# A change to a kernel

A Trainium2 kernel in raw Bass. Each change is traced through the code before it is run; then its result is given, and at the end why.

## The inputs

From the reference program:

~~~python
kernel_name = 'mk_seq_postln_d1_jaxref_r4_d4c86f'
_drawn_inputs = setup_inputs
def setup_inputs(seed: int=0):
    np.random.seed(seed)
    _w = jnp.asarray
    def _L0_attn_setup():
        import jax, jax.numpy as jnp
        import numpy as np
        B, T, D = (2, 512, 1024)
        H = 32
        HKV = 1
        HD = D // H
        key = jax.random.key(seed)
        ks = jax.random.split(key, 9)
        s = lambda fan_in: 1.0 / np.sqrt(fan_in)
        return {'x': jax.random.normal(ks[0], (B, T, D), dtype=jnp.float32), 'wq_w': jax.random.normal(ks[1], (H * HD, D), dtype=jnp.float32) * s(D), 'wq_b': jax.random.normal(ks[2], (H * HD,), dtype=jnp.float32) * 0.02, 'wk_w': jax.random.normal(ks[3], (HKV * HD, D), dtype=jnp.float32) * s(D), 'wk_b': jax.random.normal(ks[4], (HKV * HD,), dtype=jnp.float32) * 0.02, 'wv_w': jax.random.normal(ks[5], (HKV * HD, D), dtype=jnp.float32) * s(D), 'wv_b': jax.random.normal(ks[6], (HKV * HD,), dtype=jnp.float32) * 0.02, 'wo_w': jax.random.normal(ks[7], (D, H * HD), dtype=jnp.float32) * s(H * HD), 'wo_b': jax.random.normal(ks[8], (D,), dtype=jnp.float32) * 0.02}
    _L0_attn_in = _L0_attn_setup()
    def _L0_ffn_setup():
        import jax, jax.numpy as jnp
        import numpy as np
        FP8_MAX = 448.0
        EPS = 1e-12
        key = jax.random.key(seed)
        kx, kw = jax.random.split(key)
        x = jax.random.normal(kx, (8, 512, 1024), dtype=jnp.float32)
        weight = jax.random.normal(kw, (1024, 1024), dtype=jnp.float32) * 0.02
        return {'x': x, 'weight': weight}
    _L0_ffn_in = _L0_ffn_setup()
    _d = {'L0_attn_x': _L0_attn_in['x'], 'L0_attn_wq_w': _L0_attn_in['wq_w'], 'L0_attn_wq_b': _L0_attn_in['wq_b'], 'L0_attn_wk_w': _L0_attn_in['wk_w'], 'L0_attn_wk_b': _L0_attn_in['wk_b'], 'L0_attn_wv_w': _L0_attn_in['wv_w'], 'L0_attn_wv_b': _L0_attn_in['wv_b'], 'L0_attn_wo_w': _L0_attn_in['wo_w'], 'L0_attn_wo_b': _L0_attn_in['wo_b'], 'L0_ffn_weight': _L0_ffn_in['weight']}
    _x0 = _d['L0_attn_x']
    _d['L0_attn_x'] = jax.random.normal(jax.random.fold_in(jax.random.key(seed), 1), (2, 2048, 1024), dtype=_x0.dtype)
    del _x0
    return _d
def setup_inputs(seed=0):
    import zlib
    import numpy as np
    out = dict(_drawn_inputs(seed))
    spreads = {}
    factors = {'L0_attn_wq_b': 31.818, 'L0_attn_wk_b': 64.0, 'L0_attn_wo_b': 3.015}
    for name, (base, spread) in spreads.items():
        noise = np.random.default_rng([zlib.crc32(name.encode()), seed]).standard_normal(out[name].shape)
        drawn = base * np.exp(spread * noise) if base else spread * noise
        out[name] = jnp.asarray(drawn.astype(out[name].dtype))
    for name, factor in factors.items():
        out[name] = (out[name] * factor).astype(out[name].dtype)
    return out
~~~

## The kernel

This version passes the check below. Parts that the changes do not touch are left out, as marked.

~~~python
from contextlib import ExitStack
import concourse.bass as bass
from concourse import mybir
F32 = mybir.dt.float32
F32R = mybir.dt.float32r
BF16 = mybir.dt.bfloat16
I32 = mybir.dt.int32
ALU = mybir.AluOpType
ACT = mybir.ActivationFunctionType
AX = mybir.AxisListType
RMAX = bass.bass_isa.ReduceOp.max
P = 128
FP8_MAX = 448.0
SCALE_EPS = 1e-12
LN_EPS = 1e-5
EXP_SAFE = 60.0
MASKED = -3.0e38
def build(nc, x_t, x, w_qkv, b_qkv, w_o, b_o, w_f, out, B, T, H):
    D = x.shape[1]
    HD = D // H
    KT = D // P
    NB = 512
    TB = B * T // NB
    JB = T // NB
    QT = NB // P
    TT = T // P
    TILES = B * TT
    HG = P // HD
    G = H // HG
    MT = G + 1
    NH = D // 512
    SR = 3 * HD
    SM = SR + 2
    SCALE = float(HD) ** -0.5
    SAFE_NORMS = (EXP_SAFE / SCALE) ** 2
    SLOTS = QT
    TILES_KEPT = 4
    REPS = HD // HG
    FIXED = 4 + HG
    LN = 8
    LN2 = 6
    assert HG == 4 and NH == 2 and TB == KT and G == 2 * QT and JB % 2 == 0 and TT % 2 == 0 and TILES % 4 == 0
    q_hi_d = nc.dram_tensor("q_hi_d", (TB, H * HD, NB), F32).ap()
    q_lo_d = nc.dram_tensor("q_lo_d", (TB, H * HD, NB), F32).ap()
    max_d = nc.dram_tensor("max_d", (2, TB, H, NB), F32).ap()
    wf_sim_d = nc.dram_tensor("wf_sim_d", (P, KT, D), F32).ap()
    x1_d = nc.dram_tensor("x1_d", (TILES, P, D), F32).ap()
    x_tiles = x.rearrange("(n p) d -> n p d", p=P)
    out_tiles = out.rearrange("(n p) d -> n p d", p=P)
    ctx = ExitStack()
    def sem(name):
        return ctx.enter_context(nc.semaphore(name))
    with ctx:
        def sb(name, shape, dt=F32, stack=ctx):
            return stack.enter_context(nc.sbuf_tensor(name, shape, dt))
        ident = sb("ident", [P, P])
        amax_x = sb("amax_x", [P, TILES])
# ... lines 58 to 65 left out
        moments = sb("moments", [P, 2, 4])
# ... lines 67 to 76 left out
            bias = sb("bias", [P, MT], F32, s)
# ... lines 78 to 92 left out
        with ExitStack() as s:
# ... lines 94 to 100 left out
            s.enter_context(nc.sbuf_tensor("wo_stage_rest", [P, 2 * D - 2 * P], F32))
# ... lines 102 to 114 left out
            res = sb("res", [P, 2, D], F32, s)
            q_st = [t[:].rearrange("p h (c n) -> p (h c) n", n=P) for t in (q_st0, q_st1, q_st2)]
        with ExitStack() as s:
            wf_hi = sb("wf_hi", [P, KT, D], F32R, s)
            s.enter_context(nc.sbuf_tensor("bo_place", [P, D], F32))
            wf_lo = sb("wf_lo", [P, KT, D], F32R, s)
            s.enter_context(nc.sbuf_tensor("res_place", [P, D], F32))
# ... lines 122 to 129 left out
        bank = ctx.enter_context(nc.psum_tensor("bank", [P, 8, 512], F32))
        Y_BANK, DEN_BANK, KV_BANK = 7, 6, 6
# ... lines 132 to 179 left out
        pv_done = sem("pv_done")
        acc_done = sem("acc_done")
        den_done = sem("den_done")
        den_read = sem("den_read")
        spread_done = sem("spread_done")
        pv_moved = sem("pv_moved")
        att_ready = sem("att_ready")
        att_hi_cut = sem("att_hi_cut")
        att_cut = sem("att_cut")
        y_done = sem("y_done")
        y_read = sem("y_read")
        res_in = [sem("res_in0"), sem("res_in1")]
        ln1 = sem("ln1")
        x1_sent = [sem("x1_sent0"), sem("x1_sent1")]
        piece_in = sem("piece_in")
        piece_clip = sem("piece_clip")
        piece_sent = sem("piece_sent")
        wf_in = [sem(f"wf_in{k}") for k in range(KT)]
        scale_steps = sem("scale_steps")
        wf_hi_cut, wf_cut = sem("wf_hi_cut"), sem("wf_cut")
        g_all = sem("g_all")
        x1_in = [sem(f"x1_in{i}") for i in range(4)]
        sim_ready = sem("sim_ready")
        t_done = sem("t_done")
        t_hi = sem("t_hi")
        t_lo = sem("t_lo")
# ... lines 206 to 209 left out
        PAIR = 2 * (TT + 1)
        pairs = [(b, k) for b in range(B) for k in range(TT // 2)]
        tiles = [(b, i) for b, k in pairs for i in (TT - 1 - k, k)]
        groups = []
        for p in range(len(pairs)):
            a, c = 2 * p, 2 * p + 1
            if p < len(pairs) - 1:
                groups += [(a, 0), (c, 0), (a, 1), (c, 1)]
            else:
                groups += [(a, 0), (a, 1), (c, 0), (c, 1)]
        lengths = [tiles[q][1] + 1 for q, u in groups]
        begins = [sum(lengths[:n]) for n in range(len(groups))]
        steps = [(n, t) for n in range(len(groups)) for t in range(lengths[n])]
        STEPS = len(steps)
        SLOTS_OVER = 14
        den_at = []
        for n in range(len(groups)):
            at = begins[n] + lengths[n] + 1
            den_at.append(max(at, den_at[-1] + 4) if n else at)
        group_of_den = {at: n for n, at in enumerate(den_at)}
        group_of_end = {begins[n] + lengths[n] - 1: n for n in range(len(groups))}
        last_group = {q: n for n, (q, u) in enumerate(groups)}
        def places(q):
            p, second = divmod(q, 2)
            if p < len(pairs) - 2:
                names = (21, 24, 29, 30, 32, 37, 38, 40, 42) if second else (4, 7, 12, 13, 15, 20, 21, 23, 25)
                base = (p + 1) * PAIR
            elif p == len(pairs) - 2:
                names = (17, 20, 23, 24, 26, 29, 30, 32, 33) if second else (4, 7, 10, 11, 13, 16, 17, 19, 20)
                base = (p + 1) * PAIR
            else:
                names = (39, 40, 40, 41, 40, 40, 41, 42, 43) if second else (30, 33, 34, 35, 36, 37, 38, 39, 40)
                base = p * PAIR
            return [base + at for at in names]
        def at_place(name):
            return {places(q)[name]: q for q in range(TILES)}
        SPLIT, HALF0, HALF0_END, SUM0, HALF1, HALF1_END, SUM1, SCALE_ROW, LARGEST = range(9)
        split_at, sum0_at, sum1_at = at_place(SPLIT), at_place(SUM0), at_place(SUM1)
        scale_at, largest_at = at_place(SCALE_ROW), at_place(LARGEST)
        fillers = {}
        for q in range(TILES):
            at = places(q)
            for half, first, last in ((0, at[HALF0], at[HALF0_END]), (1, at[HALF1], at[HALF1_END])):
                for place in range(first, last + 1):
                    fillers.setdefault(place, []).append((q, half, place - first, last - first + 1))
        PIECE_EVERY, PIECE_CLIP = 6, 4
        def tile_row(q):
            return tiles[q][0] * TT + tiles[q][1]
        def key_tile(s):
            n, t = steps[s]
            b, i = tiles[groups[n][0]]
            return b * TT + (i if t == 0 else t - 1)
        def attended(n):
            q, u = groups[n]
            return flat(att[:, q % TILES_KEPT, u * HG:(u + 1) * HG])
        def y_bank(q, half):
            return DEN_BANK if q == TILES - 1 and half == 1 else Y_BANK
        def wait_apart(eng, semaphore, value):
            eng.wait_ge(semaphore, value)
            eng.sem_inc(passed, 1)
        def one(ap):
            return ap.rearrange("p a n -> p (a n)")
        def flat(ap):
            return ap.rearrange("p k n -> p (k n)")
        block = ctx.enter_context(nc.Block())
        @block.sync
        def _(sp):
            sp.dma_start(bias[:], b_qkv).then_inc(b_in, 16)
            def load_w(m):
                if m >= 2:
                    sp.wait_ge(w_cut, m - 1)
                sp.dma_start(w_stage[:, m % 2], w_qkv[:, m]).then_inc(w_in[m % 2], 16)
# ... lines 282 to 304 left out
            def part_of(n):
                q, u = groups[n]
                b, i = tiles[q]
                return b * JB + i // QT, slice(u * H // 2, (u + 1) * H // 2), slice(i % QT * P, (i % QT + 1) * P)
            def load_queries(n):
                tb, heads, cols = part_of(n)
                for rows, src in ((0, q_hi_h), (HD, q_lo_h), (2 * HD, q_hi_h)):
                    sp.dma_start(q_st[n % 3][rows:rows + HD].bitcast(F32), src[tb, :, heads, cols]).then_inc(q_in[n % 3], 16)
            def load_maxima(n):
                tb, heads, cols = part_of(n)
                sp.dma_start(q_st[n % 3][SR:SM].bitcast(F32), max_d[:, tb, heads, cols]).then_inc(q_in[n % 3], 16)
# ... lines 316 to 356 left out
            for s in range(STEPS + SLOTS_OVER):
# ... lines 358 to 364 left out
                if k < KT:
                    if place == 0:
                        if k >= 1:
                            sp.wait_ge(piece_sent, 16 * k)
                        sp.dma_start(piece[:], w_f[:, k]).then_inc(piece_in, 16)
                    if place == PIECE_CLIP + 1:
                        sp.wait_ge(piece_clip, 2 * k + 2)
                        sp.dma_start(wf_sim_d[:, k], piece[:]).then_inc(piece_sent, 16)
                if s in split_at:
                    q = split_at[s]
                    if q >= 2:
                        sp.wait_ge(x1_sent[q % 2], 16 * (q // 2))
                        sp.wait_ge(ln1, (q - 1) * LN)
                    sp.dma_start(res[:, q % 2], x_tiles[tile_row(q)]).then_inc(res_in[q % 2], 16)
                if s - 1 in scale_at:
                    q = scale_at[s - 1]
                    sp.wait_ge(ln1, q * LN + LN - 1)
                    sp.dma_start(x1_d[tile_row(q)], res[:, q % 2]).then_inc(x1_sent[q % 2], 16)
            sp.wait_ge(spread_done, len(groups))
            sp.wait_ge(piece_sent, 16 * KT)
            for k in range(KT):
                sp.dma_start(wf[:, k], wf_sim_d[:, k]).then_inc(wf_in[k], 16)
            sp.wait_ge(x1_sent[1], 16 * 4)
            for r in range(4):
                sp.dma_start(x1[:, r], x1_d[r]).then_inc(x1_in[r], 16)
            for i in range(2):
                sp.wait_ge(x1_sent[i], 16 * (TILES // 2))
            with sp.Fori(1, TILES // 4) as i:
                for r in range(4):
                    sp.wait_ge(f_read, i * 4 + r + 1)
                    sp.dma_start(x1[:, r], x1_d[bass.ds(i * 4 + r, 1)].rearrange("a p d -> p (a d)")).then_inc(x1_in[r], 16)
            for i in range(2):
                sp.wait_ge(y_sent[i], 16 * (TILES // 2 + 1))
        @block.gpsimd
        def _(pool):
# ... lines 400 to 420 left out
            nc.gpsimd.affine_select(out=spread[:].rearrange("p c (h d) -> p (c h) d", d=HD), in_=spread[:].rearrange("p c (h d) -> p (c h) d", d=HD),
                                    compare_op=ALU.not_equal, fill=1.0, base=0, pattern=[[-REPS, QT * HG], [0, HD]], channel_multiplier=1).then_inc(fixed, 1)
            def inverse_deviation(moments, done, before):
                wait_apart(pool, done, before + (NH + 1))
                nc.gpsimd.tensor_scalar(moments[:, 1:2], moments[:, 1:2], LN_EPS, None, ALU.add).then_inc(done, 1)
                wait_apart(pool, done, before + (NH + 2))
                nc.gpsimd.tensor_tensor(moments[:, 2:3], moments[:, 1:2], exponent[:], ALU.pow).then_inc(done, 1)
            def shift_of(moments, done, before):
                wait_apart(pool, done, before + (NH + 3))
                nc.gpsimd.tensor_scalar(moments[:, 3:4], moments[:, 0:1], moments[:, 2:3], -1.0, ALU.mult, ALU.mult).then_inc(done, 1)
            def cut_x(i, r):
                tb = i * 2 + r
                wait_apart(pool, qkv_done, tb * MT + MT)
                if r == 1:
                    pool.wait_ge(w_cut, MT)
                for half in range(2):
                    k = slice(half * KT // 2, (half + 1) * KT // 2)
                    u = tb * 2 + half
                    wait_apart(pool, xt_in, u * 16 + 16)
                    nc.gpsimd.tensor_copy(xt_hi[:, r, k], xt_raw[:, k]).then_inc(xt_hi_cut, 1)
                    pool.wait_ge(xt_hi_cut, u + 1)
                    nc.gpsimd.tensor_tensor(xt_lo[r][:, k], xt_raw[:, k], xt_hi[:, r, k].bitcast(F32), ALU.subtract).then_inc(xt_cut, 1)
# ... lines 443 to 457 left out
            nc.gpsimd.memset(share[:].bitcast(F32), 2.0 / P).then_inc(fixed, 1)
            for s in range(STEPS + SLOTS_OVER):
                if s < STEPS and steps[s][1] == 0:
                    for p in range(2):
                        pool.wait_ge(p_done, 2 * s + p + 3)
                        tri = prob[:, s % SLOTS, 2 * p:2 * p + 2].rearrange("p g (a n) -> p (g a) n", n=P)
                        nc.gpsimd.affine_select(out=tri, in_=tri, compare_op=ALU.is_ge, fill=0.0, base=0,
                                                pattern=[[0, 2 * HG], [1, P]], channel_multiplier=-1).then_inc(masked, 1)
                if s in split_at:
                    q = split_at[s]
                    pool.wait_ge(att_hi_cut, q + 1)
                    nc.gpsimd.tensor_tensor(att_lo[:], att[:, q % TILES_KEPT], att_hi[:].bitcast(F32), ALU.subtract).then_inc(att_cut, 1)
                if s in sum1_at:
                    q = sum1_at[s]
                    inverse_deviation(moments[:, q % 2], ln1, q * LN)
                    shift_of(moments[:, q % 2], ln1, q * LN)
            pool.wait_ge(scale_steps, 1)
            nc.gpsimd.partition_all_reduce(small[:, 9:10], small[:, 8:9], P, RMAX).then_inc(g_all, 1)
            pool.wait_ge(scale_steps, 4)
            pool.wait_ge(sim_ready, 2)
            def clip(i, r):
                n = i * 4 + r
                pool.wait_ge(x1_in[r % 4], i * 16 + 16 * (r // 4 + 1))
                wait_apart(pool, t_done, n + 1)
                nc.gpsimd.tensor_scalar(x_sim[:, r % 2], x1[:, r % 4], small[:, 14:15], FP8_MAX, ALU.mult, ALU.min).then_inc(sim_ready, 1)
                wait_apart(pool, sim_ready, n * 2 + 1)
                nc.gpsimd.tensor_scalar(x_sim[:, r % 2], x_sim[:, r % 2], -FP8_MAX, None, ALU.max).then_inc(sim_ready, 1)
            clip(0, 1)
            with pool.Fori(0, TILES // 4 - 1) as i:
# ... lines 487 to 495 left out
        def _(act):
# ... lines 497 to 513 left out
            def send(tb, m):
                act.wait_ge(lo_cut, tb * G + (m + 3))
                rows = slice(m * P, (m + 1) * P)
                act.dma_start(q_hi_d[bass.ds(tb, 1), rows].rearrange("a p n -> p (a n)"), part_hi[:, m % 2].bitcast(F32)).then_inc(part_sent[m % 2], 16)
                act.dma_start(q_lo_d[bass.ds(tb, 1), rows].rearrange("a p n -> p (a n)"), part_lo[:, m % 2].bitcast(F32)).then_inc(part_sent[m % 2], 16)
            def add_bias(tb, m, at):
                act.wait_ge(qkv_done, tb * MT + (at + 1 + 2 * MT))
                if m == G:
                    nc.scalar.activation(one(kv[:, bass.ds(tb, 1)]), bank[:, KV_BANK], ACT.Identity, bias=bias[:, m:m + 1]).then_inc(raw_ready, 1)
                else:
                    u = tb * G + m
                    act.wait_ge(lo_cut, u + 1)
                    nc.scalar.activation(raw[:, m % 2], bank[:, m % 2], ACT.Identity, bias=bias[:, m:m + 1]).then_inc(raw_ready, 1)
                    act.wait_ge(norm_done, u + 1)
                    nc.scalar.activation(sq[:, m % 2], bank[:, m % 2], ACT.Square, bias=bias[:, m:m + 1]).then_inc(sq_ready, 1)
            with act.Fori(0, TB - 1) as tb:
                for m in range(MT):
# ... lines 531 to 533 left out
            def square_keys(tb):
                act.wait_ge(centred, tb // JB + 1)
                if tb >= 2:
                    act.wait_ge(k_norm_done, tb - 1)
                nc.scalar.activation(k_square[0:HD, tb % 2], kv[0:HD, tb], ACT.Square).then_inc(k_sq, 1)
            def upper_wo(k):
                act.wait_ge(wo_in[k % 4], 16 * (k // 4 + 1))
                nc.scalar.activation(wo_hi[:, k], wo_stage[:, k % 4], ACT.Copy).then_inc(wo_hi_cut, 1)
# ... lines 542 to 554 left out
            with act.If(needed == 1):
                act.sem_inc(m_sent, 32 * JB)
                with act.Fori(0, B) as b:
                    with act.Fori(0, H) as h:
                        act.wait_ge(m_lo_cut, b * H + h + 2)
                        for c, part in ((0, max_hi), (1, max_lo)):
                            for j in range(JB):
                                act.dma_start(max_d[c].rearrange("t h (q p) -> (t h) q p", p=P)[bass.ds(b * (JB * H) + j * H + h, 1)].rearrange("a q p -> (a q) p"),
                                              part[j * QT:(j + 1) * QT].bitcast(F32)).then_inc(m_sent, 16)
            act.wait_ge(bo_in, 16)
            nc.scalar.activation(bo_parts[:], piece[:], ACT.Copy).then_inc(bo_cut, 1)
            for s in range(STEPS + SLOTS_OVER):
                if s < STEPS:
                    act.wait_ge(pv_done, s + 1)
                    act.wait_ge(acc_done, s + 1)
                    for p in range(2):
                        act.wait_ge(s_done, 2 * s + p + 2)
                        nc.scalar.activation(prob[:, s % SLOTS, 2 * p:2 * p + 2], bank[:, 2 * p:2 * p + 2], ACT.Exp, scale=SCALE).then_inc(p_done, 1)
                if s - 2 in group_of_end:
                    n = group_of_end[s - 2]
                    q = groups[n][0]
                    if n == 0:
                        for sent in part_sent:
                            act.wait_ge(sent, 32 * (TB * G // 2 + 1))
                    act.wait_ge(pv_done, s - 1 + SLOTS)
                    if q >= TILES_KEPT:
                        act.wait_ge(att_cut, q - TILES_KEPT + 1)
                    nc.scalar.activation(attended(n), bank[:, 4 + n % 2], ACT.Copy).then_inc(pv_moved, 1)
                if s in split_at:
                    q = split_at[s]
                    act.wait_ge(att_ready, last_group[q] + 3)
                    act.wait_ge(y_done, 2 * q)
                    nc.scalar.activation(att_hi[:], att[:, q % TILES_KEPT], ACT.Copy).then_inc(att_hi_cut, 1)
                if s in scale_at:
                    q = scale_at[s]
                    act.wait_ge(ln1, q * LN + LN - 2)
                    nc.scalar.activation(res[:, q % 2], res[:, q % 2], ACT.Identity, bias=moments[:, q % 2, 3:4], scale=moments[:, q % 2, 2:3]).then_inc(ln1, 1)
            act.wait_ge(y_done, 2 * TILES)
            for k in range(KT):
                act.wait_ge(wf_in[k], 16)
                nc.scalar.activation(wf_hi[:, k], wf[:, k], ACT.Copy).then_inc(wf_hi_cut, 1)
            def upper(r, n):
                act.wait_ge(t_done, n + 3)
                act.wait_ge(f_done, n + 1)
                nc.scalar.activation(xs_hi[:, r % 2].rearrange("p k n -> p (k n)"),
                                     bank[:, 2 * (r % 2):2 * (r % 2) + 2].rearrange("p k n -> p (k n)"), ACT.Copy).then_inc(t_hi, 1)
            def store(r, n):
                act.wait_ge(ln2, n * LN2 + 6)
                act.dma_start(out_tiles[bass.ds(n, 1)].rearrange("a p d -> p (a d)"), y2[:, r % 2]).then_inc(y_sent[r % 2], 16)
# ... lines 604 to 614 left out
        def _(dve):
            def moments_of(z, stats, moments, done, before):
                for h in range(NH):
                    nc.vector.bn_stats(stats[:, h], z[:, h * 512:(h + 1) * 512]).then_inc(done, 1)
                wait_apart(dve, done, before + NH)
                nc.vector.bn_aggr(moments[:, 0:2], stats[:]).then_inc(done, 1)
            def normalise(z, moments, done, before):
                dve.wait_ge(done, before + (NH + 3))
                nc.vector.tensor_scalar(z, z, moments[:, 0:1], moments[:, 2:3], ALU.subtract, ALU.mult).then_inc(done, 1)
            dve.sem_inc(wf_tile_read, 1)
            dve.sem_inc(norm_read, 2)
# ... lines 626 to 630 left out
            def lower_x(half):
                k = slice(half * KT // 2, (half + 1) * KT // 2)
                dve.wait_ge(xt_hi_cut, half + 1)
                nc.vector.tensor_tensor(xt_lo[0][:, k], xt_raw[:, k], xt_hi[:, 0, k].bitcast(F32), ALU.subtract).then_inc(xt_cut, 1)
# ... lines 635 to 642 left out
            def norm(tb, m):
                dve.wait_ge(norm_done, tb * G + (m + 3))
                nc.vector.reduce_max(norms[:, bass.ds(tb, 1), m:m + 1].rearrange("p a b -> p (a b)"), bank[:, 2 + m % 2], AX.X).then_inc(norm_read, 1)
            def cut_queries(tb, m, at):
                u = tb * G + m
                dve.wait_ge(raw_ready, tb * MT + (at + 3))
                dve.wait_ge(part_sent[m % 2], tb * (16 * G) + 32 * (m // 2 + 1))
                nc.vector.tensor_copy(part_hi[:, m % 2], raw[:, m % 2]).then_inc(hi_cut, 1)
                dve.wait_ge(hi_cut, u + 1)
                nc.vector.tensor_tensor(part_lo[:, m % 2], raw[:, m % 2], part_hi[:, m % 2].bitcast(F32), ALU.subtract).then_inc(lo_cut, 1)
                if m >= 1:
                    norm(tb, m - 1)
                if m == 1:
                    dve.wait_ge(wf_tile_in, tb * 16 + 16)
                    nc.vector.tensor_reduce(amax_w[:, bass.ds(tb, 1)], wf_tile[:], AX.X, ALU.max, apply_absolute_value=True).then_inc(wf_tile_read, 1)
            def sum_keys(tb, at):
                dve.wait_ge(raw_ready, tb * MT + (at + 3))
                nc.vector.reduce_sum(centre_part[0:SR, bass.ds(tb, 1)], one(kv[0:SR, bass.ds(tb, 1)]), AX.X).then_inc(k_summed, 1)
            with dve.Fori(0, TB - 1) as tb:
                for m in range(G):
# ... lines 663 to 665 left out
            def centre_keys(b):
                keys = kv[0:SR, b * JB:(b + 1) * JB]
                dve.wait_ge(k_summed, TB + 2 * b)
                nc.vector.reduce_sum(centre[0:SR, b:b + 1], centre_part[0:SR, b * JB:(b + 1) * JB], AX.X).then_inc(k_summed, 1)
                dve.wait_ge(k_summed, TB + 2 * b + 1)
                nc.vector.tensor_scalar(centre[0:SR, b:b + 1], centre[0:SR, b:b + 1], 1.0 / T, None, ALU.mult).then_inc(k_summed, 1)
                dve.wait_ge(k_summed, TB + 2 * b + 2)
                nc.vector.tensor_scalar(keys, keys, centre[0:SR, b:b + 1], None, ALU.subtract).then_inc(centred, 1)
            def lower_keys(pair):
                blocks = slice(2 * pair, 2 * pair + 2)
                dve.wait_ge(k_hi_cut, pair + 1)
                nc.vector.tensor_tensor(keys[2 * HD:SR, blocks], kv[2 * HD:SR, blocks], keys[2 * HD:SR, blocks].bitcast(F32), ALU.subtract).then_inc(k_lo_cut, 1)
            def key_norm(tb):
                dve.wait_ge(k_norm_done, tb + 1)
                nc.vector.reduce_max(norms[:, tb, G:MT], bank[:, 6 + tb % 2], AX.X).then_inc(k_norm_read, 1)
            def lower_wo(k):
                dve.wait_ge(wo_hi_cut, k + 1)
                nc.vector.tensor_tensor(wo_lo[:, k], wo_stage[:, k % 4], wo_hi[:, k].bitcast(F32), ALU.subtract).then_inc(wo_cut, 1)
# ... lines 684 to 703 left out
            dve.wait_ge(bound_steps, 1)
            nc.vector.tensor_reduce(small[:, 0:1], norms[:, :, 0:G], AX.XY, ALU.max).then_inc(bound_steps, 1)
            nc.vector.tensor_reduce(small[0:HD, 1:2], one(norms[0:HD, :, G:MT]), AX.X, ALU.max).then_inc(bound_steps, 1)
            nc.vector.tensor_reduce(small[:, 2:3], amax_w[:], AX.X, ALU.max).then_inc(bound_steps, 1)
            dve.wait_ge(bound_all, 1)
            nc.vector.tensor_tensor(small[:, 6:7], small[:, 3:4], small[:, 4:5], ALU.mult).then_inc(bound_steps, 1)
            dve.wait_ge(bound_steps, 5)
            nc.vector.tensor_scalar(flag[:], small[:, 6:7], SAFE_NORMS, None, ALU.is_gt).then_inc(flag_ready, 1)
            nc.vector.tensor_scalar(small[:, 13:14], small[:, 5:6], SCALE_EPS, None, ALU.max).then_inc(bound_steps, 1)
            dve.wait_ge(bound_steps, 6)
            nc.vector.reciprocal(small[:, 17:18], small[:, 13:14]).then_inc(bound_steps, 1)
# ... lines 715 to 720 left out
            with dve.If(needed == 1):
# ... lines 722 to 724 left out
                with dve.Fori(0, B) as b:
                    with dve.Fori(0, H) as h:
                        n = b * H + h
                        for q in range(TT):
                            scores = bank[:, 4 * (q % 2):4 * (q % 2) + 4].rearrange("p a n -> p (a n)")[:, 0:(q + 1) * P]
                            dve.wait_ge(m_s_done, n * TT + (q + 1))
                            nc.vector.reduce_max(row_max[:, q:q + 1], scores, AX.X).then_inc(m_s_read, 1)
                        dve.wait_ge(m_turned, n + 3)
                        dve.wait_ge(m_sent, n * (32 * JB) + 32 * JB)
                        nc.vector.tensor_copy(max_hi[:], bank[0:TT, 0, 0:P]).then_inc(m_hi_cut, 1)
                        dve.wait_ge(m_hi_cut, n + 1)
                        nc.vector.tensor_tensor(max_lo[:], bank[0:TT, 0, 0:P], max_hi[:].bitcast(F32), ALU.subtract).then_inc(m_lo_cut, 1)
            def invert(n):
                dve.wait_ge(den_done, n + 3)
                nc.vector.reciprocal(r_den[:], bank[:, DEN_BANK, 0:P]).then_inc(den_read, 1)
            def normalise_group(n):
                dve.wait_ge(spread_done, n + 1)
                dve.wait_ge(pv_moved, n + 3)
                nc.vector.tensor_tensor(attended(n), attended(n), bank[:, DEN_BANK], ALU.mult).then_inc(att_ready, 1)
            def add_residual(q, half):
                cols = slice(half * 512, (half + 1) * 512)
                dve.wait_ge(y_done, 2 * q + half + 1)
                dve.wait_ge(res_in[q % 2], 16 * (q // 2 + 1))
                nc.vector.tensor_tensor(res[:, q % 2, cols], bank[:, y_bank(q, half)], res[:, q % 2, cols], ALU.add).then_inc(y_read, 1)
            dve.wait_ge(bo_cut, 1)
            nc.vector.tensor_tensor(bo_parts[P // 2:P], piece[P // 2:P], bo_parts[P // 2:P].bitcast(F32), ALU.subtract).then_inc(bo_cut, 1)
            for s in range(STEPS + SLOTS_OVER):
                if s < STEPS:
# ... lines 753 to 755 left out
                        dve.wait_ge(den_done, n + 1)
                    if t == 0 and lengths[n] == 1:
                        dve.wait_ge(masked, 2 * n + 2)
                        nc.vector.tensor_copy(acc[:, n % 2], new).then_inc(acc_done, 1)
                    elif t == 1:
                        dve.wait_ge(masked, 2 * n + 2)
                        dve.wait_ge(p_done, 2 * s + 4)
                        nc.vector.tensor_tensor(acc[:, n % 2], prob[:, (s - 1) % SLOTS], new, ALU.add).then_inc(acc_done, 2)
                    elif t > 1:
                        dve.wait_ge(p_done, 2 * s + 4)
                        dve.wait_ge(acc_done, s + SLOTS)
                        nc.vector.tensor_tensor(acc[:, n % 2], acc[:, n % 2], new, ALU.add).then_inc(acc_done, 1)
                if s - 1 in group_of_den:
                    invert(group_of_den[s - 1])
                if s - 3 in group_of_den:
                    normalise_group(group_of_den[s - 3])
                k, place = divmod(s, PIECE_EVERY)
                if k < KT and place == PIECE_CLIP:
                    dve.wait_ge(piece_in, 16 * (k + 1))
                    nc.vector.tensor_scalar(piece[:], piece[:], small[:, 15:16], FP8_MAX, ALU.mult, ALU.min).then_inc(piece_clip, 1)
                    dve.wait_ge(piece_clip, 2 * k + 1)
                    nc.vector.tensor_scalar(piece[:], piece[:], -FP8_MAX, None, ALU.max).then_inc(piece_clip, 1)
                if s in sum0_at:
                    add_residual(sum0_at[s], 0)
                if s in sum1_at:
                    q = sum1_at[s]
                    add_residual(q, 1)
                    dve.wait_ge(y_read, 2 * q + 2)
                    moments_of(res[:, q % 2], stats[:, q % 2], moments[:, q % 2], ln1, q * LN)
                if s in largest_at:
                    q = largest_at[s]
                    dve.wait_ge(ln1, q * LN + LN - 1)
                    nc.vector.tensor_reduce(amax_x[:, q:q + 1], res[:, q % 2], AX.X, ALU.max, apply_absolute_value=True).then_inc(ln1, 1)
            dve.wait_ge(ln1, LN * TILES)
            nc.vector.tensor_reduce(small[:, 8:9], amax_x[:], AX.X, ALU.max).then_inc(scale_steps, 1)
            dve.wait_ge(g_all, 1)
            nc.vector.tensor_scalar(small[:, 12:13], small[:, 9:10], SCALE_EPS, None, ALU.max).then_inc(scale_steps, 1)
            dve.wait_ge(scale_steps, 2)
            nc.vector.reciprocal(small[:, 16:17], small[:, 12:13]).then_inc(scale_steps, 1)
            dve.wait_ge(scale_steps, 3)
            nc.vector.tensor_scalar(small[:, 14:15], small[:, 16:17], FP8_MAX, None, ALU.mult).then_inc(scale_steps, 1)
            dve.wait_ge(scale_steps, 4)
            dve.wait_ge(x1_in[0], 16)
            nc.vector.tensor_scalar(x_sim[:, 0], x1[:, 0], small[:, 14:15], FP8_MAX, ALU.mult, ALU.min).then_inc(sim_ready, 1)
            dve.wait_ge(sim_ready, 1)
            nc.vector.tensor_scalar(x_sim[:, 0], x_sim[:, 0], -FP8_MAX, None, ALU.max).then_inc(sim_ready, 1)
            nc.vector.tensor_tensor(small[:, 18:19], small[:, 14:15], small[:, 15:16], ALU.mult).then_inc(scale_steps, 1)
            dve.wait_ge(scale_steps, 5)
            nc.vector.reciprocal(small[:, 19:20], small[:, 18:19]).then_inc(scale_steps, 1)
            def lower_wf(k):
                dve.wait_ge(wf_hi_cut, k + 1)
                nc.vector.tensor_tensor(wf_lo[:, k], wf[:, k], wf_hi[:, k].bitcast(F32), ALU.subtract).then_inc(wf_cut, 1)
            def lower(r, n):
                dve.wait_ge(t_hi, n + 1)
                dve.wait_ge(f_done, n + 1)
                nc.vector.tensor_tensor(xs_lo[:, r % 2].rearrange("p k n -> p (k n)"),
                                        bank[:, 2 * (r % 2):2 * (r % 2) + 2].rearrange("p k n -> p (k n)"),
                                        xs_hi[:, r % 2].rearrange("p k n -> p (k n)").bitcast(F32), ALU.subtract).then_inc(t_lo, 1)
            def finish(i, r, n):
                s = r % 2
                z = y2[:, s]
                dve.wait_ge(f_done, n + 3)
                dve.wait_ge(y_sent[s], i * 32 + 16 * (r // 2 + 1))
                nc.vector.scalar_tensor_tensor(out=z, in0=bank[:, 4 + 2 * s:4 + 2 * s + NH].rearrange("p a n -> p (a n)"), scalar=small[:, 19:20],
                                               in1=x1[:, r], op0=ALU.mult, op1=ALU.add).then_inc(f_read, 1)
                dve.wait_ge(f_read, n + 5)
                moments_of(z, stats2[:, s], moments2[:, s], ln2, n * LN2)
                normalise(z, moments2[:, s], ln2, n * LN2)
# ... lines 824 to 838 left out
        def _(pe):
            THREE = ((0, 0), (1, 0), (0, 1))
# ... lines 841 to 848 left out
            def norm(tb, m):
                pe.wait_ge(sq_ready, tb * G + (m + 3))
                pe.wait_ge(norm_read, tb * G + (m + 1))
                nc.tensor.matmul(bank[:, 2 + m % 2], head_sum[:], sq[:, m % 2], start=True, stop=True).then_inc(norm_done, 1)
            def project(tb, r, m):
                pe.wait_ge(w_cut, m + 1)
# ... lines 855 to 859 left out
                for k in range(KT):
                    if k % (KT // 2) == 0:
                        pe.wait_ge(xt_cut, tb * 2 + (2 + k // (KT // 2) + 1))
                    for a, c in THREE:
                        last = nc.tensor.matmul(dst, (w_hi, w_lo)[a][:, m, k], (xt_hi[:, r], xt_lo[r])[c][:, k],
                                                start=(k == 0 and a == c == 0), stop=(k == KT - 1 and c == 1))
                last.then_inc(qkv_done, 1)
            def project_block(tb, r):
                for m in range(MT):
                    project(tb, r, m)
                    if m >= 1:
                        norm(tb, m - 1)
# ... lines 872 to 875 left out
            def turn_values():
                pe.wait_ge(raw_ready, (TB - 1) * MT + 3)
                for tt in range(TILES):
                    tb, q = tt // QT, tt % QT
                    last = nc.tensor.transpose(bank[:, 4 + tt // (TILES // 2), tt % (TILES // 2) * HD:(tt % (TILES // 2) + 1) * HD],
                                               kv[SR:P, tb, q * P:(q + 1) * P], ident[SR:P, SR:P])
                last.then_inc(v_turned, 1)
            def key_norm(tb):
                pe.wait_ge(k_sq, tb + 1)
                if tb >= 2:
                    pe.wait_ge(k_norm_read, tb - 1)
                nc.tensor.matmul(bank[:, 6 + tb % 2], head_sum[0:HD, :], k_square[0:HD, tb % 2], start=True, stop=True).then_inc(k_norm_done, 1)
# ... lines 888 to 900 left out
            with pe.If(needed == 1):
                pe.sem_inc(m_turned, 2)
                with pe.Fori(0, B) as b:
                    with pe.Fori(0, H // 2) as hp:
                        for r in range(2):
                            n = b * H + r + hp * 2
                            pe.wait_ge(m_q_in[r], b * (48 * H // 2) + hp * 48 + 48)
                            for q in range(TT):
# ... lines 909 to 912 left out
                                for c in range(q // 4 + 1):
# ... lines 914 to 917 left out
                                    if own:
                                        last = nc.tensor.matmul(dst[:, width - P:width], ident_bf[:], mask_bf[:], start=False, stop=True)
                                last.then_inc(m_s_done, 1)
                            pe.wait_ge(m_s_read, n * TT + (TT + 2))
                            nc.tensor.transpose(bank[0:TT, 0, 0:P], row_max[:], ident[:]).then_inc(m_turned, 1)
            pe.wait_ge(fixed, FIXED + 1)
            pe.wait_ge(k_lo_cut, TB // 2)
            pe.wait_ge(v_copied, 1)
            def half_projection(q, half, part, parts):
                todo = [(k, a, c) for k in range(KT) for a, c in THREE]
                cols = slice(half * 512, (half + 1) * 512)
                dst = bank[:, y_bank(q, half)]
                if part == 0:
                    pe.wait_ge(wo_cut, KT)
                    pe.wait_ge(bo_cut, 2)
                    pe.wait_ge(att_cut, q + 1)
                    if y_bank(q, half) == Y_BANK:
                        pe.wait_ge(y_read, 2 * q + half)
                    else:
                        pe.wait_ge(att_ready, len(groups) + 2)
                    nc.tensor.matmul(dst, share[:], bo_parts[:, cols], start=True, stop=False, skip_group_check=True)
                for at in range(len(todo) * part // parts, len(todo) * (part + 1) // parts):
                    k, a, c = todo[at]
                    last = nc.tensor.matmul(dst, (att_hi, att_lo)[a][:, k], (wo_hi, wo_lo)[c][:, k, cols],
                                            start=False, stop=(at == len(todo) - 1), skip_group_check=True)
                if part == parts - 1:
                    last.then_inc(y_done, 1)
            def scores(s):
                n, t = steps[s]
                if t == 0:
                    pe.wait_ge(q_in[n % 3], 64 * (n // 3 + 1))
                queries = q_st[n % 3].rearrange("p (a g) n -> p a g n", g=HG)
                k = key_tile(s)
                for p in range(2):
                    pe.wait_ge(p_done, 2 * s + p + 1)
                    for g in (2 * p, 2 * p + 1):
                        last = nc.tensor.matmul(bank[:, g].rearrange("p (a n) -> p a n", n=P), keys[:, k // QT, k % QT * P:(k % QT + 1) * P], queries[:, :, g], start=True, stop=True)
                    last.then_inc(s_done, 1)
            def weigh_values(s):
                n, t = steps[s]
                if t == 0:
                    pe.wait_ge(pv_moved, n + 1)
                    pe.wait_ge(masked, 2 * n + 2)
                pe.wait_ge(p_done, 2 * s + 4)
                k = key_tile(s)
                for g in range(HG):
                    last = nc.tensor.matmul(bank[g * HD:(g + 1) * HD, 4 + n % 2], v_t[:, k // QT, k % QT], prob[:, s % SLOTS, g],
                                            start=(t == 0), stop=(t == lengths[n] - 1), skip_group_check=True)
                last.then_inc(pv_done, 1)
            def denominators(n):
                pe.wait_ge(att_ready, n + 2)
                pe.wait_ge(acc_done, begins[n] + lengths[n] + SLOTS)
                for g in range(HG):
                    for c in range(QT):
                        last = nc.tensor.matmul(bank[c * HD:(c + 1) * HD, DEN_BANK, 0:P], head_col[:, g], acc[:, n % 2, g, c * P:(c + 1) * P],
                                                start=(g == 0), stop=(g == HG - 1), skip_group_check=True)
                last.then_inc(den_done, 1)
            def spread_out(n):
                pe.wait_ge(den_read, n + 1)
                for c in range(QT):
                    last = nc.tensor.matmul(bank[:, DEN_BANK, c * P:(c + 1) * P], spread[:, c], r_den[:], start=True, stop=True)
                last.then_inc(spread_done, 1)
            for s in range(-1, STEPS + SLOTS_OVER):
                if s + 1 < STEPS:
                    scores(s + 1)
                if 1 <= s <= STEPS:
                    weigh_values(s - 1)
                if s in group_of_den:
                    denominators(group_of_den[s])
                if s - 3 in group_of_den:
                    spread_out(group_of_den[s - 3])
                for q, half, part, parts in fillers.get(s, []):
                    half_projection(q, half, part, parts)
            def turn(r, n):
                pe.wait_ge(sim_ready, n * 2 + 2)
                pe.wait_ge(t_lo, n + 1)
                for k in range(KT):
                    last = nc.tensor.transpose(bank[:, 2 * (r % 2) + k // 4, (k % 4) * P:(k % 4 + 1) * P], x_sim[:, r % 2, k * P:(k + 1) * P], ident[:])
                last.then_inc(t_done, 1)
            def product(r, n):
                pe.wait_ge(t_lo, n + 3)
                pe.wait_ge(f_read, n + 3)
                for h in range(NH):
                    cols = slice(h * 512, (h + 1) * 512)
                    for k in range(KT):
                        pe.wait_ge(wf_cut, k + 1)
                        for a, c in THREE:
                            last = nc.tensor.matmul(bank[:, 4 + 2 * (r % 2) + h], (xs_hi, xs_lo)[a][:, r % 2, k], (wf_hi, wf_lo)[c][:, k, cols],
                                                    start=(k == 0 and a == c == 0), stop=(k == KT - 1 and c == 1))
                last.then_inc(f_done, 1)
            pe.wait_ge(y_read, 2 * TILES)
            turn(0, 0)
            with pe.Fori(0, TILES // 4 - 1) as i:
# ... lines 1011 to 1019 left out
HEADS = 32
def kernel(L0_attn_x, L0_attn_wq_w, L0_attn_wq_b, L0_attn_wk_w, L0_attn_wk_b, L0_attn_wv_w, L0_attn_wv_b,
# ... lines 1022 to 1026 left out
    B, T, D = x.shape
    kt = D // P
    def by_partition(w):
        return np.ascontiguousarray(w.reshape(kt, P, -1).transpose(1, 0, 2))
# ... lines 1031 to 1044 left out
    aps = {n: nc.dram_tensor(n, a.shape, mybir.dt.from_np(a.dtype), kind="ExternalInput").ap() for n, a in arrays.items()}
    out = nc.dram_tensor("out", (B * T, D), F32, kind="ExternalOutput").ap()
# ... lines 1047 to 1050 left out
~~~

## The check

Each version is built for the chip and then run in the instruction-level simulator with its race detector on. The run must end, and the outputs must be finite and agree with the reference within bounds. A version can fail by a data race, a semaphore race, a deadlock, NaN or inf, wrong values, a read of memory that it has not written, or a refusal by the build. The simulator fills memory that was never written with NaN and refuses most reads of bytes that still belong to an earlier tile. The race detector takes semaphore waits and drains, with what follows from them, as order. Queue order serves between TensorE's matmuls and transposes, except in the row-tile case below; on another engine it does not order a compute instruction's write after an earlier compute instruction's read, whatever the distance. It also counts as data races, when nothing orders them, two engines on one PSUM bank and 32-partition quadrant, reads included; two matmuls from different row tiles of one tiling mode into one bank and quadrant; and two Pool instructions in which different Q7 cores both read or both write the same 16 partitions, the cores being counted from each operand's start partition. A wait on an engine's compute instruction covers its earlier compute instructions. Most reads of SBUF or PSUM bytes last written under another tensor's name are refused, padding included.

## Change 1, to the kernel above

~~~diff
--- before.py
+++ after.py
@@ -221,37 +221,41 @@
         begins = [sum(lengths[:n]) for n in range(len(groups))]
         steps = [(n, t) for n in range(len(groups)) for t in range(lengths[n])]
         STEPS = len(steps)
-        SLOTS_OVER = 14
+        BATCHES = STEPS // 2
+        BATCHES_OVER = 5
+        SLOTS_OVER = 2 * BATCHES_OVER
         den_at = []
         for n in range(len(groups)):
-            at = begins[n] + lengths[n] + 1
-            den_at.append(max(at, den_at[-1] + 4) if n else at)
+            at = (begins[n] + lengths[n] + 2) // 2
+            den_at.append(max(at, den_at[-1] + 2) if n else at)
         group_of_den = {at: n for n, at in enumerate(den_at)}
-        group_of_end = {begins[n] + lengths[n] - 1: n for n in range(len(groups))}
+        moved_at = {}
+        for n in range(len(groups)):
+            moved_at.setdefault((begins[n] + lengths[n] - 1) // 2 * 2 + 3, []).append(n)
         last_group = {q: n for n, (q, u) in enumerate(groups)}
         def places(q):
             p, second = divmod(q, 2)
             if p < len(pairs) - 2:
-                names = (21, 24, 29, 30, 32, 37, 38, 40, 42) if second else (4, 7, 12, 13, 15, 20, 21, 23, 25)
+                names = (21, 24, 30, 30, 32, 38, 38, 39, 44, 45) if second else (4, 6, 12, 12, 14, 20, 20, 22, 27, 28)
                 base = (p + 1) * PAIR
             elif p == len(pairs) - 2:
-                names = (17, 20, 23, 24, 26, 29, 30, 32, 33) if second else (4, 7, 10, 11, 13, 16, 17, 19, 20)
+                names = (17, 20, 24, 24, 26, 30, 30, 31, 34, 35) if second else (4, 6, 10, 10, 12, 16, 16, 18, 22, 23)
                 base = (p + 1) * PAIR
             else:
-                names = (39, 40, 40, 41, 40, 40, 41, 42, 43) if second else (30, 33, 34, 35, 36, 37, 38, 39, 40)
+                names = (39, 40, 40, 40, 40, 40, 40, 40, 41, 42) if second else (31, 34, 34, 34, 36, 36, 36, 37, 40, 41)
                 base = p * PAIR
             return [base + at for at in names]
         def at_place(name):
             return {places(q)[name]: q for q in range(TILES)}
-        SPLIT, HALF0, HALF0_END, SUM0, HALF1, HALF1_END, SUM1, SCALE_ROW, LARGEST = range(9)
-        split_at, sum0_at, sum1_at = at_place(SPLIT), at_place(SUM0), at_place(SUM1)
+        SPLIT, HALF0, HALF0_END, SUM0, HALF1, HALF1_END, SUM1, DEVIATION, SCALE_ROW, LARGEST = range(10)
+        split_at, sum0_at, sum1_at, deviation_at = at_place(SPLIT), at_place(SUM0), at_place(SUM1), at_place(DEVIATION)
         scale_at, largest_at = at_place(SCALE_ROW), at_place(LARGEST)
         fillers = {}
         for q in range(TILES):
             at = places(q)
             for half, first, last in ((0, at[HALF0], at[HALF0_END]), (1, at[HALF1], at[HALF1_END])):
-                for place in range(first, last + 1):
-                    fillers.setdefault(place, []).append((q, half, place - first, last - first + 1))
+                for place in range(first // 2, last // 2 + 1):
+                    fillers.setdefault(place, []).append((q, half, place - first // 2, (last - first) // 2 + 1))
         PIECE_EVERY, PIECE_CLIP = 6, 4
         def tile_row(q):
             return tiles[q][0] * TT + tiles[q][1]
@@ -467,8 +471,8 @@
                     q = split_at[s]
                     pool.wait_ge(att_hi_cut, q + 1)
                     nc.gpsimd.tensor_tensor(att_lo[:], att[:, q % TILES_KEPT], att_hi[:].bitcast(F32), ALU.subtract).then_inc(att_cut, 1)
-                if s in sum1_at:
-                    q = sum1_at[s]
+                if s in deviation_at:
+                    q = deviation_at[s]
                     inverse_deviation(moments[:, q % 2], ln1, q * LN)
                     shift_of(moments[:, q % 2], ln1, q * LN)
             pool.wait_ge(scale_steps, 1)
@@ -570,13 +574,12 @@
                     for p in range(2):
                         act.wait_ge(s_done, 2 * s + p + 2)
                         nc.scalar.activation(prob[:, s % SLOTS, 2 * p:2 * p + 2], bank[:, 2 * p:2 * p + 2], ACT.Exp, scale=SCALE).then_inc(p_done, 1)
-                if s - 2 in group_of_end:
-                    n = group_of_end[s - 2]
+                for n in moved_at.get(s, []):
                     q = groups[n][0]
                     if n == 0:
                         for sent in part_sent:
                             act.wait_ge(sent, 32 * (TB * G // 2 + 1))
-                    act.wait_ge(pv_done, s - 1 + SLOTS)
+                    act.wait_ge(pv_done, begins[n] + lengths[n] + SLOTS)
                     if q >= TILES_KEPT:
                         act.wait_ge(att_cut, q - TILES_KEPT + 1)
                     nc.scalar.activation(attended(n), bank[:, 4 + n % 2], ACT.Copy).then_inc(pv_moved, 1)
@@ -765,10 +768,10 @@
                         dve.wait_ge(p_done, 2 * s + 4)
                         dve.wait_ge(acc_done, s + SLOTS)
                         nc.vector.tensor_tensor(acc[:, n % 2], acc[:, n % 2], new, ALU.add).then_inc(acc_done, 1)
-                if s - 1 in group_of_den:
-                    invert(group_of_den[s - 1])
-                if s - 3 in group_of_den:
-                    normalise_group(group_of_den[s - 3])
+                if s % 2 == 0 and s // 2 in group_of_den:
+                    invert(group_of_den[s // 2])
+                if s % 2 == 0 and s // 2 - 1 in group_of_den:
+                    normalise_group(group_of_den[s // 2 - 1])
                 k, place = divmod(s, PIECE_EVERY)
                 if k < KT and place == PIECE_CLIP:
                     dve.wait_ge(piece_in, 16 * (k + 1))
@@ -977,17 +980,24 @@
                 for c in range(QT):
                     last = nc.tensor.matmul(bank[:, DEN_BANK, c * P:(c + 1) * P], spread[:, c], r_den[:], start=True, stop=True)
                 last.then_inc(spread_done, 1)
-            for s in range(-1, STEPS + SLOTS_OVER):
-                if s + 1 < STEPS:
-                    scores(s + 1)
-                if 1 <= s <= STEPS:
-                    weigh_values(s - 1)
-                if s in group_of_den:
-                    denominators(group_of_den[s])
-                if s - 3 in group_of_den:
-                    spread_out(group_of_den[s - 3])
-                for q, half, part, parts in fillers.get(s, []):
+            def between(u):
+                if u in group_of_den:
+                    denominators(group_of_den[u])
+                if u - 1 in group_of_den:
+                    spread_out(group_of_den[u - 1])
+                for q, half, part, parts in fillers.get(u, []):
                     half_projection(q, half, part, parts)
+            for u in range(BATCHES):
+                scores(2 * u)
+                between(u)
+                scores(2 * u + 1)
+                if u >= 1:
+                    weigh_values(2 * u - 2)
+                    weigh_values(2 * u - 1)
+            weigh_values(STEPS - 2)
+            weigh_values(STEPS - 1)
+            for u in range(BATCHES, BATCHES + BATCHES_OVER):
+                between(u)
             def turn(r, n):
                 pe.wait_ge(sim_ready, n * 2 + 2)
                 pe.wait_ge(t_lo, n + 1)
~~~

### Trace

1. The hunks, in order.
- Tables: `SLOTS_OVER` 14 becomes 10. `den_at` counts batches of two steps, `moved_at` replaces `group_of_end`, and `places` gains `DEVIATION`. `fillers` is keyed by batch.
- Pool: `inverse_deviation`/`shift_of` move from `sum1_at` to `deviation_at` (`ln1`, `moments`).
- ACT: the move of banks 4/5 to `att` follows `moved_at`, and the `pv_done` value is written another way.
- DVE: `invert` runs at s = 2·den_at, `normalise_group` at 2·den_at + 2 (bank 6, `r_den`).
- PE: batches of scores(2u), between(u), scores(2u+1), then two `weigh_values`.

2. Constants. TT=16, TILES=32 and PAIR=34, with 16 pairs and 64 groups. STEPS=544 is even, so BATCHES=272. Pair 0 has lengths 16,1,16,1, and pair 15 has 9,9,8,8. The loops of the other engines reach s=553, and between(u) reaches u=276.

3. Can the score/exp/value pipeline stall? From the printed waits `p_done` is taken to start at 2, and `pv_done` and `acc_done` at 4. exp(2u) needs `pv_done` 2u+1, that is pv(2u-4), issued in batch u-1. exp(2u+1) needs pv(2u-3), also batch u-1. scores(2u+1) needs exp(2u), whose scores precede between(u). weigh(2u-2) and weigh(2u-1) use finished exps. At the end weigh(542) and weigh(543) follow batch 271. This closes.

4. The move of `att`. For an end step e, pv(e) sits in batch e//2+1, and the move is at ACT s = 2(e//2)+3. For e=15 and e=16 (pair 0) the moves are at s=17 and s=19. exp(17) needs only pv(13), then `act.wait_ge(pv_done, begins[n] + lengths[n] + SLOTS)` gives 20, which is pv(15), in batch 8 after scores(17). Where e=32 and e=33 both map to s=35, the list is in group order and the banks alternate. weigh of group n at t=0 needs `pv_moved` n+1, the group two back, whose move stands before the exp that the batch needs. The last move is s=545, below 554. `att_cut` q-3 belongs to a split one pair earlier. It closes.

5. Denominators in pair 0: group 0 has e=15, u=9; group 1 has e=16, at=9 pushed to 11; group 2 has e=32, u=17; group 3 has e=33, u=19. denominators(1) at u=11 needs normalise(0), at DVE s=20, which needs spread_out(0) in between(10). invert(0) at s=18 needs between(9), after scores(18). acc(18) needs exp(18), already fed. The lines that wait on `den_done` before `acc` is reused are partly left out. For group 2, den(0) in between(9) needs only acc(15), so the value n+1 does not block at s=17 or s=18. Group 63 has e=543 (offset 33 from 510): u offset 18, invert at offset 36, spread 19, normalise 38. It closes.

6. Tile places in the ordinary pairs. First tile: split 4, half 0 in batches 3 to 6, sum0 at 12, half 1 in batches 7 to 10, sum1 at 20, deviation 22, scale 27, largest 28. Second tile: split 21, batches 12 to 15, sum0 30, batches 16 to 19, sum1 38, deviation 39, scale 44, largest 45. The next split is at 38: ACT waits `y_done` 2q, given in between(19) after scores(38), and exp(38) stands before the split. Its `att_ready` comes from normalise at offset 36 at the latest. Its half 0 starts in batch 20. No two halves share a batch.

7. `ln1` in the ordinary pairs: does one tile end its eight increments before the next begins? Largest 28 precedes sum1 38, and largest 45 precedes the next sum1 at 54. `res` loading at split q waits for `ln1` (q-1)·8, which is tile q-2 complete, long met. Each count means one thing here.

8. The last two pairs all use base 510. q=28: sum1 16, largest 23. q=29: sum1 30, largest 35. q=30: split 31, sum0 34, sum1 36, deviation 37, scale 40, largest 41. q=31: split 39, both halves in batch offset 20, sum0 and sum1 at 40, deviation 40, scale 41, largest 42. So sum1 of tile 31 (s=550) comes on DVE before largest of tile 30 (s=551). Does any wait in sum1 need that increment?

9. Values of `ln1`. Tiles 0 to 29 leave 240. Tile 30: two `bn_stats` make 242, `bn_aggr` 243, Pool 244, 245 and 246. ACT at s=550 waits `q * LN + LN - 2` = 246 and makes 247. The eighth, from `amax_x`, belongs to DVE s=551.

10. DVE at s=550 runs `moments_of(..., ln1, q * LN)` with before=248. Two `bn_stats` add 2, then `wait_apart(dve, done, before + NH)` asks for 250. Available: 240 + 7 + 2 = 249. The missing increment is `nc.vector.tensor_reduce(amax_x[:, q:q + 1], ...)` of tile 30, behind this wait on the same queue.

11. Can another engine supply one? Pool's `inverse_deviation` for tile 31 first waits for 248+3=251. ACT's scale of tile 31 waits for 254. SP only waits on `ln1`. Nothing else increments it in the printed lines. DVE stays at 249 against 250.

12. Is s=550 reached? Half 1 of tile 31 uses bank 6 and waits `att_ready` 66, met by normalise(63) at DVE offset 38. Half 0 waits `y_read` 62, from sum1 of tile 30 at offset 36. `att_cut` 32 comes from the split at offset 39, whose `y_done` 62 is given in batch offset 18. So `y_done` reaches 64 and both sums run; `y_read` reaches 64.

13. A second effect: SP waits `ln1` 247 for the store of tile 30 at s=551. Before it, 246 is certain: the projection needs Pool's `att_cut` 32, after its three increments. The 247th could be ACT's scale or a `bn_stats` of tile 31, since nothing orders the two. This is a possible semaphore race. In time the scale precedes the 50 matmuls and two adds, so the count would normally come from ACT.

14. Weighing. The batch schedule, banks and moves hold. The swapped order at offsets 40 and 41 gives a wait short by one on every schedule. The ambiguous 247 is real but depends on how the detector treats it, so it ranks second. The forecast is a hang at DVE s=550.

Verdict before the run: it deadlocks (chance of passing: 4 in 100).

### Result

The version failed with a semaphore race.

~~~text
SemaphoreRace: DVE (I-8616) increments semaphore 173:ln1 from 247 to 248 and is not ordered after SP (I-717)'s wait for it >= 247, which can be met by Activation (I-5670) (incremented it to 247) and also by this update: on hardware the wait may pass after either.
~~~

## Trying a fix

Step 13 found this race, and steps 9 and 10 its source: SP waits `ln1` 247 for tile 30; Activation's scale supplies 247, while tile 31's first `bn_stats` makes 248. Tile 30's `LARGEST` must precede offset 40; `SCALE_ROW` must move with it. Earlier tiles keep that order.

~~~diff
--- before.py
+++ after.py
@@ -243,5 +243,5 @@
                 base = (p + 1) * PAIR
             else:
-                names = (39, 40, 40, 40, 40, 40, 40, 40, 41, 42) if second else (31, 34, 34, 34, 36, 36, 36, 37, 40, 41)
+                names = (39, 40, 40, 40, 40, 40, 40, 40, 41, 42) if second else (31, 34, 34, 34, 36, 36, 36, 37, 38, 39)
                 base = p * PAIR
             return [base + at for at in names]
~~~

Tile 30 now scales at offset 38, after Pool's three steps at 37. DVE waits for 247 at 39 and makes 248 before tile 31's `bn_stats`, so those increments follow the counted ones and the wait for 250 is met. The scale needs nothing from tile 31's split. No keys collide. The remaining risk is a fault in the left-out lines or the final phase that the stop concealed; it looks small. Chance of passing: 90 in 100.

The patched version passed the check.

The run confirms that the order of places carried the race, and it reached the end with no stop at the wait for 250; the patched version was not run on a chip. The patch cures the fault and keeps the batch schedule; it gives up two of the change's places for tile 30. "`LARGEST` must precede offset 40" is too strong: moving tile 31's `SUM1` later than 41, with its later places, would restore the order too. "`SCALE_ROW` must move with it" is also too strong: with `LARGEST` at 39 and the scale left at 40, DVE would wait at 39 for Activation's 247, and by the printed waits Activation's split at 39 needs nothing that DVE does after offset 38 (not run).

## Why change 1 failed

The rule comes from the message: no update that a wait does not count may be able to meet it in place of those that it counts. An uncounted increment is safe once it is ordered after the wait, or after the increments that the wait counts. In the kernel before the change, tile 30's largest stood at 40 and tile 31's second sum at 41, so DVE's wait for Activation's increment came first.

A chip would be harmed: the store could be released before `res` is scaled, if unlikely in time. By the printed waits, DVE would also stop short of its next count (not run).

The trace in hindsight. Step 14 went wrong: "The ambiguous 247 is real but depends on how the detector treats it, so it ranks second." Step 13 had already found the reported pair.

What was left unchecked is which fault is met first. The check fails a semaphore race in its own right. DVE's first `bn_stats` increments before `wait_apart(dve, done, before + NH)` is reached, so issue order on DVE exposes the race before the hang.

Step 13's remark that the count "would normally come from ACT" is right about timing, and the run showed it, but timing orders nothing.

The arithmetic of steps 9 to 12 recounts correctly. That hang is a second fault, masked by the first and never seen in a run; the patched version does not have it.

To carry over. When a schedule change lets one tile's steps start before the previous tile's last ones on a semaphore shared by several engines, check each pending wait against every increment that could supply its value: one that the wait does not count must be ordered after the wait or after the increments that it counts. If the same overlap also leaves a later wait short, the ambiguous increment ahead of that wait is met first.
